# A change to a kernel

A Trainium2 kernel in raw Bass. Each change is traced through the code before it is run; then its result is given, and at the end why.

## The inputs

From the reference program:

~~~python
kernel_name = 'mk_conv_preact_d2_conv_nchw32_f63137'
_drawn_inputs = setup_inputs
def setup_inputs(seed: int = 0):
    np.random.seed(seed)
    _w = jnp.asarray
    def _rec_inputs():
        import jax
        import jax.numpy as jnp
        _gk = jax.random.key(seed)
        x = 7.22e-05 + 1 * jax.random.normal(jax.random.fold_in(_gk, 1), (4, 32, 256, 256), jnp.float32)
        return x
    x = _rec_inputs()
    def _L0_conv_setup():
        import jax, jax.numpy as jnp
        import numpy as np
        PI = np.pi
        EPS_A = 0.0001
        def _frft_1d(x, a):
            a = jnp.clip(a, EPS_A, 2.0 - EPS_A)
            N = x.shape[-1]
            x = jnp.fft.ifftshift(x, axes=-1)
            alpha = a * PI / 2.0
            tan_a2 = jnp.tan(a * PI / 4.0)
            sin_a = jnp.sin(alpha)
            n = jnp.arange(N, dtype=jnp.float32) - N // 2
            c1 = jnp.exp(-1j * PI * n ** 2 * tan_a2 / N)
            c2 = jnp.exp(-1j * PI * n ** 2 / (N * sin_a))
            y = jnp.fft.ifft(jnp.fft.fft(x * c1, axis=-1) * c2, axis=-1)
            y = y * c1 / jnp.sqrt(jnp.abs(sin_a) + 1e-12)
            return jnp.fft.fftshift(y, axes=-1)
        def _frft2d(x, ax, ay):
            y = _frft_1d(x, ay)
            y = jnp.swapaxes(_frft_1d(jnp.swapaxes(y, -1, -2), ax), -1, -2)
            return y
        key = jax.random.key(seed)
        kx, = jax.random.split(key, 1)
        B, C, H, W = (4, 32, 256, 256)
        x = jax.random.normal(kx, (B, C, H, W), dtype=jnp.float32)
        alpha = jnp.float32(0.5)
        w = jnp.zeros((C, 2 * C), dtype=jnp.float32)
        w = w.at[jnp.arange(C), jnp.arange(C)].set(1.0)
        return {'x': x, 'alpha': alpha, 'w': w}
    _L0_conv_all = _L0_conv_setup()
    _L0_conv_in = {k: v for k, v in _L0_conv_all.items() if k in ('alpha', 'w', )}
    del _L0_conv_all
    def _L1_conv_setup():
        import jax, jax.numpy as jnp
        import numpy as np
        key = jax.random.key(seed)
        k1, k2 = jax.random.split(key)
        x = jax.random.normal(k1, (8, 32, 252, 252), dtype=jnp.float32)
        weight = jax.random.normal(k2, (32, 32, 5, 5), dtype=jnp.float32)
        return {'x': x, 'weight': weight}
    _L1_conv_all = _L1_conv_setup()
    _L1_conv_in = {k: v for k, v in _L1_conv_all.items() if k in ('weight', )}
    del _L1_conv_all
    return {
        "x": x,
        "L0_conv_alpha": _L0_conv_in["alpha"],
        "L0_conv_w": _L0_conv_in["w"],
        "L1_conv_weight": _L1_conv_in["weight"],
    }
def setup_inputs(seed=0):
    import zlib
    import numpy as np
    out = dict(_drawn_inputs(seed))
    spreads = {}
    factors = {}
    for name, (base, spread) in spreads.items():
        noise = np.random.default_rng([zlib.crc32(name.encode()), seed]).standard_normal(out[name].shape)
        drawn = base * np.exp(spread * noise) if base else spread * noise
        out[name] = jnp.asarray(drawn.astype(out[name].dtype))
    for name, factor in factors.items():
        out[name] = (out[name] * factor).astype(out[name].dtype)
    return out
~~~

## The kernel

This version passes the check below. Parts that the changes do not touch are left out, as marked.

~~~python
from contextlib import ExitStack
import numpy as np
import concourse.bass as bass
from concourse import mybir
P = 128
F32 = mybir.dt.float32
F16 = mybir.dt.float16
I32 = mybir.dt.int32
ALU = mybir.AluOpType
ACT = mybir.ActivationFunctionType
AX_X = mybir.AxisListType.X
PI = float(np.float32(np.pi))
# ... lines 13 to 15 left out
TWO_PI_A = 6.28125
TWO_PI_B = float(np.float32(2 * np.pi - TWO_PI_A))
TWO_PI_C = float(np.float32(2 * np.pi - TWO_PI_A - np.float64(np.float32(2 * np.pi - TWO_PI_A))))
# ... lines 19 to 24 stand in the diff
    B, C, H, W = x.shape
    Q = P // C
# ... lines 27 to 64 stand in the diff
        quadm = sb("quadm", [P, P])
        ones = sb("ones", [P, P])
        tiny = sb("tiny", [P, 1])
# ... lines 68 to 70 left out
        res = sb("res", [P, 4, 2, W])
# ... lines 72 to 74 left out
        convw_raw = sq[:, :].rearrange("p a b c w -> p (a b c w)")[:, 0:3 * KT * P]\
# ... lines 76 to 82 left out
        outs = sb("outs", [P, 2, 2, W])
        ang_s = sb("ang_s", [P, 3, 3])
        sc = sb("sc", [P, 16])
        bst1 = sb("bst1", [P, C, 6])
        mv1 = sb("mv1", [P, NPAIR, 2])
        gn1 = sb("gn1", [P, 6, NPAIR])
        bst2 = sb("bst2", [P, NBLK, 6])
        gn2 = sb("gn2", [P, 16])
# ... lines 91 to 96 left out
        S = {n: ctx.enter_context(nc.semaphore(n)) for n in names}
        raw_in = [S["raw_in0"], S["raw_in1"]]
        res_in = [S[f"res_in{i}"] for i in range(4)]
        x1_out = [S[f"x1_out{i}"] for i in range(4)]
        st_in = [S["st_in0"], S["st_in1"]]
        first_in = [S["first_in0"], S["first_in1"]]
        cv_out = [S["cv_out0"], S["cv_out1"]]
        x_rows = x.rearrange("b c (k p) w -> b p c k w", p=P)
        x_stat = x.rearrange("b c (p r) w -> b p c (r w)", p=P)
# ... lines 106 to 114 stand in the diff
        class Pair:
# ... lines 116 to 125 stand in the diff
            for u in range(15, n + 3):
                ahead(u - 15)
                step(u, u % 4, {HALF - 1: Pair(HALF - 2, 0, HALF // 2 - 1, 1), HALF + 1: Pair(HALF - 1, 1, HALF // 2 - 1, 1)}.get(u))
# ... lines 129 to 143 stand in the diff
                return pair.c + (HALF // 2 * self.h + 1)
            def ended(self, u, pair):
                if not self.conv:
# ... lines 147 to 168 left out
        GCOL = ((0, 0, EW), (3 * EW, 1, OW))
        def gcol_part(j):
            base, first, n = GCOL[j]
            part = parts[:, j, :].rearrange("p (i n) -> p i n", i=2)[:, :, first:first + n]
# ... lines 173 to 178 left out
        block = ctx.enter_context(nc.Block())
        @block.sync
        def _(sp):
# ... lines 182 to 194 left out
            def load_raw(hf, g, k, free=False):
                if not free:
                    wait(sp, "raw_n", hf.pairs + g - 1)
                sp.dma_start(raw[:, k, :, :, :], x_rows[bass.ds(hf.b, 1), :, bass.ds(2 * g, 2), :, :]
                             .rearrange("b p c k w -> (b p) c k w")).then_inc(raw_in[k], 16)
            sp.wait_ge(S["primed"], 1)
            for g in range(C // 4):
                if g >= 2:
                    wait(sp, "st1_done", 4 * (g - 1))
                sp.dma_start(four_channels(g % 2), x_stat[0, :, 4 * g:4 * g + 4, :]).then_inc(first_in[g % 2], 16)
# ... lines 205 to 245 stand in the diff
                load_raw(hf, 0, 0, free=True)
            def ahead(hf, k):
                if hf and k in (1, 2):
                    load_raw(hf, k + 1, k - 1)
            def half(hf):
# ... lines 251 to 255 left out
                        load_raw(hf, 2 * i + (k + 4), k)
                if hf.h == 0 and hf.conv:
                    start_conv(b - 1)
# ... lines 259 to 265 stand in the diff
                    if e is not None:
                        load_chunk(b - 1, e)
                    if hf.stat(u) is not None:
                        load_stats(b + 1, u - 3)
# ... lines 270 to 279 stand in the diff
                            store_out(b - 1, c, k)
                    if isinstance(u, int) and u == 2 and after(hf):
                        pre(after(hf))
                walk(sp, step, hf.n, lambda k: None, lambda k: ahead(after(hf), k))
            def last():
# ... lines 285 to 287 left out
                with sp.Fori(0, HALF // 2 - 1) as i:
                    for e, buf in enumerate((x1t, x1t_more)):
                        load_chunk(B - 1, 2 * i + (e + 2), buf, 2)
                        for k in range(2):
                            store_out(B - 1, 2 * i + e, k)
                for e in (HALF - 2, HALF - 1):
# ... lines 294 to 300 stand in the diff
            batches(sp, half, last)
        @block.gpsimd
        def _(pool):
# ... lines 304 to 307 left out
            nc.gpsimd.memset(Gmid[:, :], 0.0).then_inc(S["setup_p"], 1)
            pool.wait_ge(S["gcol_hi"], 1)
            for j in range(2):
                part, hi, lo = gcol_part(j)
                ins = nc.gpsimd.tensor_tensor(lo, part, hi, ALU.subtract)
            ins.then_inc(S["gcol_lo"], 1)
# ... lines 314 to 332 left out
            def half(hf):
# ... lines 334 to 341 left out
                def step(u, s, pair):
                    if hf.has(u):
                        n = hf.blocks(u)
                        pool.wait_ge(S["sq_done"], hf.first + u + 1)
                        nc.gpsimd.tensor_tensor(sq[:, s % 2, 0, 0:n], sq[:, s % 2, 0, 0:n], sq[:, s % 2, 1, 0:n], ALU.add)\
                            .then_inc(S["sum_done"], 1)
                    if hf.has(u - 1):
                        v, t, m = u - 1, (s + 3) % 4, hf.blocks(u - 1)
                        pool.wait_ge(S["rec_done"], hf.first + v + 1)
                        nc.gpsimd.tensor_tensor(ang[:, t, 0:m], trf[:, t, 0:m, 0, :], sq[:, t % 2, 0, 0:m], ALU.mult)\
                            .then_inc(S["u_done"], 1)
                    if hf.has(u):
                        pool.wait_ge(S["r_done"], hf.first + u + 1)
                        nc.gpsimd.tensor_tensor(sq[:, s % 2, 0, 0:n], sq[:, s % 2, 1, 0:n], mag[:, s, 0:n], ALU.add)\
                            .then_inc(S["d_done"], 1)
                    e = hf.next_chunk(pair, 0)
                    if e is not None:
                        chunk_differences(hf.b - 1, e)
                    e = hf.next_chunk(pair, 1)
                    if e is not None:
                        chunk_lo(hf.b - 1, e, 1 - pair.k)
# ... lines 363 to 377 left out
        def _(act):
            A = nc.scalar
# ... lines 380 to 384 left out
            for j in range(2):
                part, hi, lo = gcol_part(j)
                ins = A.copy(hi, part)
            ins.then_inc(S["gcol_hi"], 1)
            act.wait_ge(S["gcol_lo"], 1)
            for j in range(2):
                _, hi, lo = gcol_part(j)
                for im, to in zip((hi[:, 1, :], lo[:, 1, :]), minus_im(j)):
                    ins = A.activation(to, im, ACT.Copy, scale=-1.0)
# ... lines 394 to 397 left out
            def root_of_variance2(cb):
                act.wait_ge(S["gn2_v"], cb * 4 + 3)
                A.activation(gn2[:, 5:6], gn2[:, 4:5], ACT.Sqrt).then_inc(S["gn2_a"], 1)
            def pair_hi(hf, g, k):
                wait(act, "raw_n", hf.pairs + g + 1)
                A.copy(split[:, k, 0], fold[:, k % 2]).then_inc(S["raw_hi"], 1)
            def normalise(hf, g, k):
                act.wait_ge(S["link1"], (hf.b + 1) * LINKS1)
                act.wait_ge(raw_in[k], (hf.pairs + g) * 8 + (16 - 8 * k))
                A.activation(raw[:, k, 1], raw[:, k, 1], ACT.Identity, bias=gn1[:, 5, bass.ds(g, 1)],
                             scale=gn1[:, 4, bass.ds(g, 1)]).then_inc(S["norm_done"], 1)
            def chunk_hi(cb, e, k, buf=x1t):
                act.wait_ge(S["xc_dif"], cb * HALF + e + 1)
# ... lines 411 to 417 stand in the diff
                if hf and k == 0:
                    normalise(hf, 0, 0)
                    normalise(hf, 1, 1)
                    pair_hi(hf, 0, 0)
                if hf and k == 1:
                    pair_hi(hf, 1, 1)
                if hf and k == 2:
                    normalise(hf, 2, 0)
# ... lines 426 to 433 stand in the diff
                    pair_hi(hf, g + AHEAD, (k + AHEAD) % 4)
                    if not isinstance(g, int) or g + AHEAD + 1 < NPAIR:
                        normalise(hf, g + (AHEAD + 1), (k + AHEAD + 1) % 2)
# ... lines 437 to 466 left out
                def step(u, s, pair):
                    c = hf.ended(u, pair)
                    if c is not None:
                        rows_out(hf.b - 1, c, 1)
                    if hf.has(u):
                        n = hf.blocks(u)
                        act.wait_ge(S["s2_mm"], hf.first + u + 1)
                        k = 2 * (s % 2)
                        A.copy(odd[:, s % 2, 0:n, :], psum[:, k:k + n, 2 * EW:512])
                        A.copy(trf[:, s, 0:n, :, 0:EW:EW - 1], psum[:, k:k + n, 0:2 * EW]
                               .rearrange("p j (i w) -> p j i w", i=2)[:, :, :, 0:EW:EW - 1]).then_inc(S["odd_done"], 1)
                    angle(u, s)
                    e = hf.next_chunk(pair, 1)
                    if e is not None:
                        chunk_hi(hf.b - 1, e, 1 - pair.k)
                    roots(u, s)
                    if pair is not None and hf.conv and pair.j:
                        rows_out(hf.b - 1, pair.c + HALF // 2 * hf.h, 0)
                def start(k):
                    if k == 2 and hf.h == 1 and hf.stats:
                        root_of_variance1(hf.b + 1)
# ... lines 488 to 504 left out
        def _(dve):
            V = nc.vector
            chain = [0]
            def link(ins):
                chain[0] += 1
                ins.then_inc(S["link"], 1)
                dve.wait_ge(S["link"], chain[0])
# ... lines 512 to 539 left out
            link(V.reciprocal(sc[:, 4:5], acc[:, 2:3]))
            link(V.tensor_tensor(sc[:, 5:6], acc[:, 1:2], sc[:, 4:5], ALU.mult))
            link(V.tensor_scalar(sc[:, 6:7], acc[:, 0:1], float(W), None, ALU.mult))
# ... lines 543 to 549 stand in the diff
            link(V.tensor_scalar(th[:, 0:2], th[:, 0:2], sc[:, 5:6], 1.0 / W, ALU.mult, ALU.mult))
            link(V.tensor_scalar(th[:, 4:260], th[:, 4:260], sc[:, 5:6], 1.0 / W, ALU.mult, ALU.mult))
            link(V.tensor_scalar(th[:, 2:4], th[:, 2:4], sc[:, 7:8], None, ALU.mult))
# ... lines 553 to 560 left out
            V.tensor_scalar(kk, kk, -1.0, HALF_PI, ALU.mult, ALU.add).then_inc(S["setup_v"], 1)
# ... lines 562 to 564 left out
            for t in range(2):
                for k in range(2):
                    V.tensor_scalar(kern[:, t, k, 0:256], dft[:, t, k, :], cos_[:, 2 + k:3 + k], None, ALU.mult)
                    ins = V.tensor_scalar(kern[:, t, k, 256:512], dft[:, t, k, :], sc[:, 10 + k:11 + k], None, ALU.mult)
# ... lines 569 to 580 left out
            for j, (t0, t1, ur, ui, gr, gi) in enumerate(work):
                V.tensor_scalar(t0, psum[:, j, 0:256], sc[:, 12 + j // 2:13 + j // 2], None, ALU.mult)
                ins = V.tensor_scalar(t1, psum[:, j, 0:256], sc[:, 14 + j // 2:15 + j // 2], None, ALU.mult)
            link(ins)
            for j, (t0, t1, ur, ui, gr, gi) in enumerate(work):
                V.scalar_tensor_tensor(ur, psum[:, j, 256:512], sc[:, 14 + j // 2:15 + j // 2], t0, ALU.mult, ALU.add)
                ins = V.scalar_tensor_tensor(ui, psum[:, j, 256:512], sc[:, 12 + j // 2:13 + j // 2], t1,
                                             ALU.mult, ALU.subtract)
            link(ins)
            for t0, t1, ur, ui, gr, gi in work:
# ... lines 591 to 593 left out
                ins = V.tensor_tensor(t0, ur, rs, ALU.mult)
            link(ins)
            for t0, t1, ur, ui, gr, gi in work:
                V.tensor_tensor(gr, gr, t1, ALU.add)
                ins = V.tensor_tensor(gi, gi, t0, ALU.subtract)
            ins.then_inc(S["parts_done"], 1)
            dve.wait_ge(S["parts_done"], 1)
# ... lines 601 to 616 stand in the diff
                    dve.wait_ge(st_in[k], (b - 1) * (16 * NPAIR) + 16 * p + 16)
                    V.bn_stats(bst1[:, bass.ds(2 * p + k, 1), :].rearrange("p c s -> p (c s)"), stat_in[:, k, :])\
                        .then_inc(S["st1_done"], 1)
            def link1(ins, b, n):
                ins.then_inc(S["link1"], 1)
                dve.wait_ge(S["link1"], b * LINKS1 + n)
            mean, var, w0, w1 = (gn1[:, n, :] for n in range(4))
            def spread1(b):
                dve.wait_ge(S["st1_done"], (b + 1) * C + PRIME["st1_done"])
                V.memset(gn1[:, 2:4, :], 0.0)
                for g in range(NPAIR):
                    ins = V.bn_aggr(mv1[:, g, :], bst1[:, 2 * g:2 * g + 2, :].rearrange("p c s -> p (c s)"))
                ins.then_inc(S["st1_v"], 1)
            def mean1(b):
# ... lines 631 to 633 left out
                V.tensor_tensor(w0, w0, w0, ALU.mult).then_inc(S["st1_v"], 1)
            def scale1(b):
# ... lines 636 to 641 left out
                link1(V.reciprocal(w0, w1), b, 3)
                link1(V.tensor_tensor(w0, w0, var, ALU.mult), b, 4)
# ... lines 644 to 650 stand in the diff
            mean1(0)
            scale1(0)
            def link2(ins, b, n):
                ins.then_inc(S["link2"], 1)
                dve.wait_ge(S["link2"], b * LINKS2 + n)
            def fold_pair(hf, g, k):
                dve.wait_ge(S["link1"], (hf.b + 1) * LINKS1)
                dve.wait_ge(raw_in[k], (hf.pairs + g) * 8 + (16 - 8 * k))
                V.tensor_scalar(raw[:, k, 0], raw[:, k, 0], gn1[:, 4, bass.ds(g, 1)], gn1[:, 5, bass.ds(g, 1)],
                                ALU.mult, ALU.add).then_inc(S["norm_own"], 1)
                wait(dve, "raw_lo", hf.pairs + g - 1)
# ... lines 662 to 668 left out
                V.tensor_copy(e[:, :, :, 0].rearrange("p f n -> p n f"), a[:, :, 0:P + 1:P]).then_inc(S["raw_n"], 1)
# ... lines 670 to 672 left out
            def normalise_x1(cb, e, buf=x1t, loads=None):
                dve.wait_ge(S["xc_in" if buf is x1t else "xc_more_in"], (cb * HALF + e + 1 if loads is None else loads) * 16)
                V.tensor_scalar(buf[:, 0:CB, 1:1 + W], buf[:, 0:CB, 1:1 + W], gn2[:, 11:12], gn2[:, 12:13],
                                ALU.mult, ALU.add).then_inc(S["xc_pad"], 1)
                dve.wait_ge(S["xc_pad"], cb * HALF + e + 1)
# ... lines 678 to 681 left out
            def add_middle(cb, c):
                dve.wait_ge(S["cv_mm"], cb * (3 * HALF) + 3 * c + 2)
                for k in range(2):
                    wait(dve, "cv_part", cb * NOUT + 2 * c + (k + 1))
                    V.scalar_tensor_tensor(outs[:, k], psum[:, 6, :].rearrange("p (j w) -> p j w", j=2), gn2[:, 9:10],
# ... lines 687 to 699 stand in the diff
                dve.wait_ge(S["gn2_v"], b * 4 + 2)
                V.scalar_tensor_tensor(gn2[:, 4:5], sums2[:, 2:3], EPS, gn2[:, 3:4], ALU.add, ALU.add)\
                    .then_inc(S["gn2_v"], 1)
# ... lines 703 to 727 stand in the diff
                V.tensor_scalar(convw[:, 0], convw_raw[:, :, :, :], gn2[:, 14:15], None, ALU.mult)\
                    .then_inc(S["w_ready"], 1)
                wait(dve, "w_ready", b * 2 + 1)
                V.scalar_tensor_tensor(convw[:, 1], convw_raw[:, :, :, :], gn2[:, 14:15], convw[:, 0],
                                       ALU.mult, ALU.subtract).then_inc(S["w_ready"], 1)
            def half(hf):
# ... lines 734 to 743 stand in the diff
                        product_lo(2 * g + e, (2 * k + e) % 4)
                parts = {1: mean2, 3: var2, 4: scale2, 5: factor2} if hf.h == 0 and hf.conv else {}
# ... lines 746 to 760 left out
                def step(u, s, pair):
                    c = hf.ended(u, pair)
                    if c is not None:
                        add_middle(b - 1, c)
                    if hf.has(u):
                        n, k = hf.blocks(u), 2 * (s % 2)
                        dve.wait_ge(S["odd_done"], hf.first + u + 1)
                        ev = psum[:, k:k + n, 0:2 * EW].rearrange("p j (i w) -> p j i w", i=2)[:, :, :, 1:EW - 1]
                        od = odd[:, s % 2, 0:n, :].rearrange("p j (i w) -> p j i w", i=2)
                        V.tensor_tensor(trf[:, s, 0:n, :, 1:EW - 1], ev, od, ALU.add)
                        V.tensor_tensor(trf[:, s, 0:n, :, W - 1:EW - 1:-1], ev, od, ALU.subtract).then_inc(S["y_free"], 1)
                    if hf.has(u - 1):
                        v, t, m = u - 1, (s + 3) % 4, hf.blocks(u - 1)
                        d = sq[:, t % 2, 0, 0:m]
                        dve.wait_ge(S["d_done"], hf.first + v + 1)
                        V.reciprocal(d, d).then_inc(S["rec_done"], 1)
                    if hf.has(u - 2):
                        v, t, m = u - 2, (s + 2) % 4, hf.blocks(u - 2)
                        dve.wait_ge(S["sgn_done"], hf.first + v + 1)
                        V.scalar_tensor_tensor(ang[:, t, 0:m], ang[:, t, 0:m], float(np.pi / 4), trf[:, t, 0:m, 1, :],
# ... lines 781 to 792 stand in the diff
                        for e in range(m):
                            V.bn_stats(bst2[:, bass.ds(2 * v + (e + 2 * HALF * hf.h), 1), :].rearrange("p c s -> p (c s)"),
                                       res[:, t, e, :]).then_inc(S["st2_done"], 1)
                    if hf.stat(u) is not None:
                        pair_stats(b + 1, u - 3)
                    e = hf.next_chunk(pair, 0)
                    if e is not None:
                        normalise_x1(b - 1, e)
                def start(k):
                    if hf.h == 1 and hf.stats:
                        (spread1, mean1, scale1)[k](b + 1)
# ... lines 804 to 820 left out
        def _(pe):
            T = nc.tensor
            pe.wait_ge(S["g_ready"], 1)
            for j, r, tables in ((0, 0, (0,)), (1, 0, (1,)), (2, 1, (0, 1))):
                terms = [(t, k) for t in tables for k in range(2)]
                for t, k in terms:
                    ins = T.matmul(psum[:, j, :], dft[:, t, k, P * r:P * r + P], kern[:, t, k, :],
                                   start=(t, k) == terms[0], stop=(t, k) == terms[-1])
            ins.then_inc(S["setup_mm"], 1)
            def sum1(b, n):
# ... lines 831 to 834 left out
                else:
                    T.matmul(sums1_sq, ones[:, :], gn1[:, 2, :], start=True, stop=True).then_inc(S["st1_p"], 1)
            def sum2(cb, n):
                pe.wait_ge(S["gn2_v"], cb * 4 + (1, 2, 4)[n])
                to, by, of = ((sums2[:, 0:2], quadm, gn2[:, 0:2]), (sums2[:, 2:3], quadm, gn2[:, 7:8]),
# ... lines 840 to 846 stand in the diff
                wait(pe, "xc_lo", cb * HALF + chunk + 1)
                passes = [(kx, xt, wt) for kx in range(KT) for xt, wt in ((0, 0), (1, 0), (0, 1))]
                cut = len(passes) // 2
                for n, mine in ((0, passes), (1, passes[:cut])) if j == 0 else ((1, passes[cut:]), (2, passes)):
                    if n == 0:
                        wait(pe, "cv_part", cb * NOUT + 2 * chunk - 1)
                    if n == 1 and j == 0:
                        wait(pe, "cv_free", cb * NOUT + 2 * chunk)
                    if n == 2:
                        wait(pe, "cv_part", cb * NOUT + 2 * chunk)
                    blocks = (slice(0, 6, 5), slice(1, 4, 2), slice(2, 5, 2))[n]
                    for kx, xt, wt in mine:
                        ins = T.matmul(psum[:, 5 + n, :], convw[:, wt, (0, 2, 1)[n], kx, :],
                                       conv_in[:, k, xt, blocks, 4 - kx:4 - kx + W],
                                       start=(kx, xt, wt) == passes[0], stop=(kx, xt, wt) == passes[-1])
# ... lines 862 to 869 stand in the diff
                    first = not isinstance(hf.first, int) or hf.first > 0
                    if first and s == 0:
                        wait(pe, "y_free", hf.first)
                    if first and s == 2:
                        pe.wait_ge(S["x1_done"], hf.first)
                    if s >= 2 and hf.conv:
                        wait(pe, "cv_free", (b - 1) * NOUT + HALF * hf.h)
                    if sums is not None:
                        sum2(b - 1, sums)
                    for f in range(2):
# ... lines 880 to 882 left out
                        for kb in range(NB):
                            for xt, gt in ((0, 0), (0, 1), (1, 0)):
                                ins = T.matmul(psum[:, 2 * s + f, :].rearrange("p (i r) -> p i r", i=2)[:, :, 0:R],
# ... lines 886 to 928 left out
                def step(u, s, pair):
                    if isinstance(u, int) and u == 0:
                        wait(pe, "s1_free", hf.chans + C)
                    def part():
                        if pair is not None and hf.conv:
                            conv_part(b - 1, pair.c + HALF // 2 * hf.h, pair.k, pair.j)
                    early = isinstance(u, int) and u in (0, HALF + 1)
                    if early:
                        part()
                    if hf.has(u):
                        transform(u, s, hf.blocks(u))
                    if hf.has(u - 3):
                        mix(u - 3, (s + 1) % 4, hf.blocks(u - 3))
                    if not early:
                        part()
                def start(k):
                    if k and hf.h == 1 and hf.stats:
                        sum1(b + 1, k - 1)
# ... lines 947 to 958 left out
def kernel(**inputs):
# ... lines 960 to 963 left out
    B, C, H, W = x.shape
    Q = P // C
    w0 = np.asarray(inputs["L0_conv_w"])
    w1 = np.asarray(inputs["L1_conv_weight"])
    KT = w1.shape[-1]
# ... lines 969 to 985 stand in the diff
    frq = (n - W // 2).astype(np.float64) ** 2
    grid_sq = np.concatenate([pos.reshape(2, P).T, frq.reshape(2, P).T, np.tile(pos, (P, 1))], axis=1).astype(np.float32)
# ... lines 988 to 996 left out
    args.append(nc.dram_tensor("x1_dram", (B, P, H // Q + 1, W), f32, kind="Internal").ap())
# ... lines 998 to 1000 left out
~~~

## The check

Each version is built for the chip and then run in the instruction-level simulator with its race detector on. The run must end, and the outputs must be finite and agree with the reference within bounds. A version can fail by a data race, a semaphore race, a deadlock, NaN or inf, wrong values, a read of memory that it has not written, or a refusal by the build. The simulator fills memory that was never written with NaN and refuses most reads of bytes that still belong to an earlier tile.

## Change 1, to the kernel above

~~~diff
--- before.py
+++ after.py
@@ -19,6 +19,7 @@
 ROUND = 12582912.0
 X_SCALE = 64.0
 G_SCALE = 4096.0
+ROW_SCALE = 64.0
 W_SCALE = 128.0
 EPS = 1e-5
 def frft_conv_kernel(nc, x, alpha, grid_sq, dft_cos, dft_sin, mix_w, conv_w, tap, quad_mean, out, x1_dram):
@@ -27,38 +28,38 @@
     NPAIR = C // 2
     NB = H // P
     EW, OW = W // 2 + 1, W // 2 - 1
-    NBLK = H // Q + 1
-    NUNIT = NBLK // 2 + 1
+    NBLK = H // Q
+    NUNIT = NBLK // 2
     HALF = NUNIT // 2
-    ROWS = (HALF * 2 * Q, HALF * 2 * Q + Q)
-    RMAX = ROWS[1]
-    EXT = H + 4
+    R = HALF * 2 * Q
     WP = W + 4
     KT = 5
     NOUT = H // Q // 2
     AHEAD = 3
     LINKS1 = 10
-    LINKS2 = 15
+    LINKS2 = 14
+    RES_IN = (19, 16, 16, 16)
+    X1_OUT = (14, 8, 8, 10)
     CB = 5
-    assert P == Q * C and NB == 2 and NBLK == 65 and NUNIT == 33 and NOUT == 2 * HALF
+    assert P == Q * C and NB == 2 and NBLK == 64 and NUNIT == 32 and NOUT == 2 * HALF
     with ExitStack() as ctx:
         def sb(name, shape, dt=F32):
             return ctx.enter_context(nc.sbuf_tensor(name, shape, dt))
         psum = ctx.enter_context(nc.psum_tensor("psum", [P, 8, 512], F32))
-        arena = sb("arena", [P, 8 * RMAX * C // 2])
+        arena = sb("arena", [P, 8 * R * C // 2])
         Zflat = arena[:, :].bitcast(F16).rearrange("p (l n) -> p l n", l=8)
-        Z = arena[:, :].bitcast(F16).rearrange("p (t k r c) -> p t k r c", t=2, k=4, c=C)
+        Z = arena[:, :].bitcast(F16).rearrange("p (t k j c q) -> p t k j c q", t=2, k=4, c=C, q=Q)
         dft = arena[:, 0:1024].rearrange("p (s k m) -> p s k m", s=2, k=2)
         kern = arena[:, 1024:3072].rearrange("p (s k n) -> p s k n", s=2, k=2)
         part_tmp = arena[:, 3072:6144].rearrange("p (i n) -> p i n", n=256)
         parts = arena[:, 6144:7680].rearrange("p (j n) -> p j n", j=3)
         g_sum = arena[:, 7680:8192]
         grid = arena[:, 8192:8712].rearrange("p (i n) -> p i n", i=2)
-        Zmid = sb("Zmid", [P, RMAX * C], F16)
-        Grow = sb("Grow", [P, 2, NB, 2, EXT], F16)
+        Zmid = sb("Zmid", [P, R * C], F16)
+        Grow = sb("Grow", [P, 2, NB, 2, H], F16)
         Gcol = sb("Gcol", [P, 2, 3 * (EW + OW)], F16)
         Gmid = sb("Gmid", [P, 2 * EW], F16)
-        neg_mid = sb("neg_mid", [1, 2, EW], F16)
+        mid = sb("mid", [1, 2, 3, EW], F16)
         mixw = sb("mixw", [P, 2, P])
         convw = sb("convw", [P, 2, 3, KT, P], F16)
         tapm = sb("tapm", [P, 2, P])
@@ -106,9 +107,12 @@
         sums1 = psum[:, 4, 192:192 + 2 * NPAIR]
         sums1_sq = psum[:, 4, 224:224 + NPAIR]
         sums2 = psum[:, 5, 240:244]
-        def rows_of(s, n):
-            return psum[:, 2 * s:2 * s + 2, :].rearrange("p j (i r) -> p (j i) r", i=2)[:, :, 0:n]
-        PRIME = {"raw_n": 2, "raw_lo": 2, "s1_free": 4, "y_free": 2, "cv_free": 2, "cv_part": 2, "cv_out0": 64, "cv_out1": 64,
+        def rows_of(s):
+            return psum[:, 2 * s:2 * s + 2, :].rearrange("p f (i r) -> p (f i) r", i=2)[:, :, 0:R]\
+                .rearrange("p k (j q) -> p k j q", q=Q)
+        def z_rows(t, c):
+            return Z[:, t, :, :, bass.ds(c, 1), :].rearrange("p k j c q -> p k j (c q)")
+        PRIME = {"raw_n": 2, "raw_lo": 2, "s1_free": 4, "y_free": 2, "cv_free": 2, "cv_part": 2, "cv_out0": 32, "cv_out1": 32,
                  "st1_done": 2, "xc_lo": 1, "w_ready": 1, "x1_out0": 16, "x1_out1": 16, "x1_out2": 16, "x1_out3": 16}
         def wait(eng, name, n):
             eng.wait_ge(S[name], n + PRIME.get(name, 0))
@@ -116,10 +120,13 @@
             def __init__(self, p, j, c, k):
                 self.p, self.j, self.c, self.k = p, j, c, k
         def walk(eng, step, n, start, ahead):
-            for u, pair in ((0, Pair(0, 0, 0, 0)), (1, None), (2, Pair(1, 1, 0, 0))):
-                start(u)
+            for u, pair in ((0, Pair(0, 0, 0, 0)), (1, None), (2, Pair(1, 1, 0, 0)), (3, Pair(2, 0, 1, 1))):
+                if u < 3:
+                    start(u)
                 step(u, u, pair)
-            with eng.Fori(0, 3) as i:
+            for u in range(4, 7):
+                step(u, u % 4, Pair(u - 1, (u - 1) % 2, (u - 1) // 2, (u - 1) // 2 % 2))
+            with eng.Fori(1, 3) as i:
                 for q in range(4):
                     step(4 * i + (q + 3), (q + 3) % 4,
                          Pair(4 * i + (q + 2), q % 2, 2 * i + (1 + q // 2), (1 + q // 2) % 2))
@@ -129,15 +136,14 @@
         class Half:
             def __init__(self, b, h, conv, stats):
                 self.b, self.h, self.conv, self.stats = b, h, conv, stats
-                self.n = HALF + h
+                self.n = HALF
                 self.first = b * NUNIT + HALF * h
                 self.pairs = (b * 2 + h) * NPAIR
                 self.chans = (b * 2 + h) * C
-                self.rows = ROWS[h]
             def has(self, v):
                 return not isinstance(v, int) or 0 <= v < self.n
             def blocks(self, v):
-                return 1 if isinstance(v, int) and v == HALF else 2
+                return 2
             def next_chunk(self, pair, j):
                 if pair is None or not self.conv or pair.j != j or (self.h and isinstance(pair.c, int) and pair.c == HALF // 2 - 1):
                     return None
@@ -205,41 +211,63 @@
             sp.wait_ge(S["g_ready"], 2)
             sp.wait_ge(S["setup_p"], 1)
             for r, (t, im) in enumerate(((0, 0), (0, 0), (1, 0), (0, 1), (0, 1), (1, 1))):
-                first = neg_mid[0:1, t, :] if im else Grow[0:1, t, 1, 0, 1:1 + EW]
-                second = Grow[0:1, t, 1, 0 if im else 1, 1:1 + EW]
-                sp.dma_start(Gmid[r:r + 1, 0:EW], first).then_inc(S["mid_in"], 16)
-                sp.dma_start(Gmid[r:r + 1, EW:2 * EW], second).then_inc(S["mid_in"], 16)
+                sp.dma_start(Gmid[r:r + 1, 0:EW], mid[0:1, t, 2 * im, :]).then_inc(S["mid_in"], 16)
+                sp.dma_start(Gmid[r:r + 1, EW:2 * EW], mid[0:1, t, 1 - im, :]).then_inc(S["mid_in"], 16)
+            def is_first(hf, u):
+                return hf.h == 0 and isinstance(u, int) and u == 0
             def load_res(hf, u, s):
                 b, h = hf.b, hf.h
-                per = 9 if s == 0 else 8
-                wait(sp, f"x1_out{s}", b * (16 * per) + 64 * h + 4 * (u - s))
-                for q in range(Q):
-                    row = 8 * u + (q - 1 + 8 * HALF * h)
-                    if isinstance(u, int) and u == 0 and h == 0 and q == 0:
-                        rows = x[bass.ds(b, 1), :, 1:4:2, :]
-                    elif isinstance(u, int) and u == HALF:
-                        r = [H - 1, H - 2, H - 3, 2][q]
-                        rows = x[bass.ds(b, 1), :, r:r + 1, :]
-                    else:
-                        rows = x[bass.ds(b, 1), :, bass.ds(row, 2, step=4), :]
-                    sp.dma_start(res[C * q:C * q + C, s, 0:hf.blocks(u), :], rows.rearrange("b c r w -> (b c) r w"))\
-                      .then_inc(res_in[s], 16)
+                past = 64 * h + 4 * (u - s)
+                if not is_first(hf, u):
+                    past = past + 16 * (X1_OUT[s] - 8) * (s == 0)
+                wait(sp, f"x1_out{s}", b * (16 * X1_OUT[s]) + past)
+                if is_first(hf, u):
+                    for q in range(Q):
+                        n = (q - 1) % H
+                        sp.dma_start(res[q::Q, s, 0, :], x[bass.ds(b, 1), :, n:n + 1, :].rearrange("b c r w -> (b c) (r w)"))\
+                            .then_inc(res_in[s], 16)
+                    sp.dma_start(res[:, s, 1, :], x[bass.ds(b, 1), :, Q - 1:2 * Q - 1, :].rearrange("b c q w -> (b c) q w"))\
+                        .then_inc(res_in[s], 16)
+                else:
+                    for j in range(2):
+                        sp.dma_start(res[:, s, j, :], x[bass.ds(b, 1), :, bass.ds(8 * u + (8 * HALF * h + Q * j - 1), Q), :]
+                                     .rearrange("b c q w -> (b c) q w")).then_inc(res_in[s], 16)
+            def store_x1(hf, v, t):
+                b = hf.b
+                sp.wait_ge(S["x1_done"], hf.first + v + 1)
+                if not is_first(hf, v):
+                    sp.dma_start(x1_dram[bass.ds(b, 1), :, bass.ds(2 * v + 2 * HALF * hf.h, 2), :]
+                                 .rearrange("b p j w -> (b p) j w"), res[:, t, :, :]).then_inc(x1_out[t], 16)
+                else:
+                    sp.dma_start(x1_dram[bass.ds(b, 1), :, 1:2, :].rearrange("b p j w -> (b p) j w"), res[:, t, 1:2, :])\
+                        .then_inc(x1_out[t], 16)
+                def row(block, q, j, of):
+                    sp.dma_start(x1_dram[bass.ds(b, 1), q::Q, block:block + 1, :].rearrange("b c j w -> (b c) (j w)"),
+                                 res[of::Q, t, j, :]).then_inc(x1_out[t], 16)
+                if is_first(hf, v):
+                    for q in range(1, Q):
+                        row(0, q, 0, q)
+                    row(0, 0, 0, 2)
+                    row(NBLK, 0, 0, 0)
+                    row(NBLK, 3, 0, 3)
+                if hf.h == 1 and isinstance(v, int) and v == HALF - 1:
+                    row(NBLK, 1, 1, 3)
+                    row(NBLK, 2, 1, 2)
             def load_chunk(cb, e, buf=x1t, ring=1):
                 wait(sp, "xc_lo", cb * HALF + e + (1 - ring))
                 sp.dma_start(buf[:, 0:CB, 1:1 + W], x1_dram[bass.ds(cb, 1), :, bass.ds(4 * e, CB), :]
                              .rearrange("b p j w -> (b p) j w")).then_inc(S["xc_in" if buf is x1t else "xc_more_in"], 16)
             def store_out(cb, c, k):
                 wait(sp, "cv_free", cb * NOUT + 2 * c + (k + 1))
-                for q in range(Q):
-                    sp.dma_start(out[bass.ds(cb, 1), :, bass.ds(16 * c + (4 * k + q), 2, step=8), :]
-                                 .rearrange("b c r w -> (b c) r w"), outs[C * q:C * q + C, k, :, :])\
-                      .then_inc(cv_out[k], 16)
+                for j in range(2):
+                    sp.dma_start(out[bass.ds(cb, 1), :, bass.ds(16 * c + (8 * j + 4 * k), Q), :]
+                                 .rearrange("b c q w -> (b c) q w"), outs[:, k, j, :]).then_inc(cv_out[k], 16)
             def load_weights(cb):
                 sp.wait_ge(S["u_done"], (cb + 1) * NUNIT)
                 sp.dma_start(convw_raw[:, 0:2], conv_w).then_inc(S["w_in"], 16)
             def start_conv(cb):
                 for s in range(4):
-                    wait(sp, f"x1_out{s}", (cb + 1) * (16 * (9 if s == 0 else 8)))
+                    wait(sp, f"x1_out{s}", (cb + 1) * (16 * X1_OUT[s]))
                 load_chunk(cb, 0)
             def pre(hf):
                 load_raw(hf, 1, 1)
@@ -259,7 +287,7 @@
                 load_res(hf, 0, 0)
                 sp.wait_ge(S["s1_free"], hf.chans + C + 4)
                 for r, (t, ri) in enumerate(((0, 0), (1, 0), (0, 0), (0, 1), (1, 1), (0, 1))):
-                    sp.dma_start(Zmid[r:r + 1, 0:hf.rows * C], Zflat[0:1, 4 * t + 2 + ri, 0:hf.rows * C])\
+                    sp.dma_start(Zmid[r:r + 1, :], Zflat[0:1, 4 * t + 2 + ri, :])\
                       .then_inc(S["zmid_in"], 16)
                 def step(u, s, pair):
                     e = hf.next_chunk(pair, 0)
@@ -270,10 +298,7 @@
                     if hf.has(u - 1) and not (isinstance(u, int) and u == 1):
                         load_res(hf, u - 1, (s + 3) % 4)
                     if hf.has(u - 3):
-                        v, t, m = u - 3, (s + 1) % 4, hf.blocks(u - 3)
-                        sp.wait_ge(S["x1_done"], hf.first + v + 1)
-                        sp.dma_start(x1_dram[bass.ds(b, 1), :, bass.ds(2 * v + 2 * HALF * hf.h, m), :]
-                                     .rearrange("b p j w -> (b p) j w"), res[:, t, 0:m, :]).then_inc(x1_out[t], 16)
+                        store_x1(hf, u - 3, (s + 1) % 4)
                     c = hf.ended(u, pair)
                     if c is not None:
                         for k in range(2):
@@ -294,7 +319,7 @@
                     for k in range(2):
                         store_out(B - 1, e, k)
                 for k in range(2):
-                    wait(sp, f"cv_out{k}", B * HALF * 64)
+                    wait(sp, f"cv_out{k}", B * HALF * 32)
             pre(Half(0, 0, False, True))
             for k in range(4):
                 ahead(Half(0, 0, False, True), k)
@@ -411,7 +436,7 @@
                 A.copy(conv_in[:, k, 0], buf[:, :, :]).then_inc(S["xc_hi"], 1)
             def rows_out(cb, c, k):
                 act.wait_ge(S["cv_mm"], cb * (3 * HALF) + 3 * c + (2 * k + 1))
-                wait(act, f"cv_out{k}", cb * (HALF * 64) + c * 64)
+                wait(act, f"cv_out{k}", cb * (HALF * 32) + c * 32)
                 A.activation(outs[:, k, :, :], psum[:, 5 + 2 * k, :].rearrange("p (j w) -> p j w", j=2),
                              ACT.Identity, bias=gn2[:, 8:9], scale=gn2[:, 9:10]).then_inc(S["cv_part"], 1)
             def ahead(hf, k):
@@ -426,8 +451,7 @@
             def half(hf):
                 def product_hi(c, s):
                     act.wait_ge(S["s1_mm"], hf.chans + c + 1)
-                    A.activation(Z[:, 0, :, 0:hf.rows, bass.ds(c, 1)].rearrange("p k r c -> p k (r c)"),
-                                 rows_of(s, hf.rows), ACT.Copy, scale=1.0 / G_SCALE).then_inc(S["z_hi"], 1)
+                    A.activation(z_rows(0, c), rows_of(s), ACT.Copy).then_inc(S["z_hi"], 1)
                 def pair(g, k):
                     for e in range(2):
                         product_hi(2 * g + e, (2 * k + e) % 4)
@@ -543,7 +567,7 @@
             link(V.reciprocal(sc[:, 7:8], sc[:, 6:7]))
             link(V.tensor_scalar(sc[:, 8:9], acc[:, 0:1], 1e-12, None, ALU.add))
             link(V.reciprocal(sc[:, 9:10], sc[:, 8:9]))
-            link(V.tensor_scalar(mixw[:, 0, :], mixw[:, 0, :], sc[:, 9:10], 1.0 / (X_SCALE * G_SCALE), ALU.mult, ALU.mult))
+            link(V.tensor_scalar(mixw[:, 0, :], mixw[:, 0, :], sc[:, 9:10], 1.0 / (ROW_SCALE * G_SCALE), ALU.mult, ALU.mult))
             link(V.tensor_scalar(mixw[:, 1, :], mixw[:, 1, :], -2.0 / float(np.pi), None, ALU.mult))
             th, kk = grid[:, 0, :], grid[:, 1, :]
             link(V.tensor_scalar(th, th, PI, None, ALU.mult))
@@ -601,16 +625,17 @@
             link(V.tensor_tensor(g_sum, parts[:, 0, :], parts[:, 1, :], ALU.add))
             rows = [full.rearrange("p (i n) -> p i n", i=2) for full in (g_sum, parts[:, 2, :])]
             for j in range(2):
-                ins = V.tensor_copy(Grow[:, 0, j, :, 1:1 + H], rows[j])
+                V.tensor_scalar(Grow[:, 0, j, :, 1:H], rows[j][:, :, 0:H - 1], ROW_SCALE / G_SCALE, None, ALU.mult)
+                V.tensor_scalar(Grow[:, 0, j, :, 0:1], rows[j][:, :, H - 1:H], ROW_SCALE / G_SCALE, None, ALU.mult)
+            link(V.tensor_copy(mid[0:1, 0, 0:2, :], rows[1][0:1, :, 0:EW]))
+            V.tensor_tensor(mid[0:1, 1, 0:2, :], rows[1][0:1, :, 0:EW], mid[0:1, 0, 0:2, :], ALU.subtract)
+            for j in range(2):
+                V.scalar_tensor_tensor(Grow[:, 1, j, :, 1:H], rows[j][:, :, 0:H - 1], ROW_SCALE / G_SCALE,
+                                       Grow[:, 0, j, :, 1:H], ALU.mult, ALU.subtract)
+                ins = V.scalar_tensor_tensor(Grow[:, 1, j, :, 0:1], rows[j][:, :, H - 1:H], ROW_SCALE / G_SCALE,
+                                             Grow[:, 0, j, :, 0:1], ALU.mult, ALU.subtract)
             link(ins)
-            for j in range(2):
-                ins = V.tensor_tensor(Grow[:, 1, j, :, 1:1 + H], rows[j], Grow[:, 0, j, :, 1:1 + H], ALU.subtract)
-            link(ins)
-            for to, of in ((0, 2), (H + 1, H - 1), (H + 2, H - 2), (H + 3, 3)):
-                for t in range(2):
-                    V.tensor_copy(Grow[:, t, :, :, to:to + 1], Grow[:, t, :, :, of:of + 1])
-            V.tensor_scalar(neg_mid[0:1, :, :], Grow[0:1, :, 1, 1, 1:1 + EW], -1.0, None, ALU.mult)\
-                .then_inc(S["g_ready"], 1)
+            V.tensor_scalar(mid[0:1, :, 2, :], mid[0:1, :, 1, :], -1.0, None, ALU.mult).then_inc(S["g_ready"], 1)
             first_stats(range(3, C // 4))
             def pair_stats(b, p):
                 for k in range(2):
@@ -644,7 +669,7 @@
                 link1(V.tensor_tensor(w0, w0, w1, ALU.add), b, 5)
                 link1(V.tensor_scalar(w0, w0, 0.5, None, ALU.mult), b, 6)
                 link1(V.reciprocal(w0, w0), b, 7)
-                link1(V.tensor_scalar(gn1[:, 4, :], w0, X_SCALE, None, ALU.mult), b, 8)
+                link1(V.tensor_copy(gn1[:, 4, :], w0), b, 8)
                 link1(V.tensor_tensor(w0, mean, gn1[:, 4, :], ALU.mult), b, 9)
                 V.tensor_scalar(gn1[:, 5, :], w0, -1.0, None, ALU.mult).then_inc(S["link1"], 1)
             spread1(0)
@@ -687,13 +712,12 @@
                                            outs[:, k], ALU.mult, ALU.add).then_inc(S["cv_free"], 1)
             def spread2(b):
                 dve.wait_ge(S["st2_done"], (b + 1) * NBLK)
-                link2(V.tensor_copy(bst2[0:C, 0, :], bst2[0:C, NBLK - 1, :]), b, 1)
                 V.memset(gn2[:, 4:8], 0.0)
-                V.bn_aggr(gn2[:, 0:2], bst2[:, 0:NBLK - 1, :].rearrange("p j s -> p (j s)")).then_inc(S["gn2_v"], 1)
+                V.bn_aggr(gn2[:, 0:2], bst2[:, :, :].rearrange("p j s -> p (j s)")).then_inc(S["gn2_v"], 1)
             def mean2(b):
                 dve.wait_ge(S["gn2_p"], b * 3 + 1)
-                link2(V.tensor_copy(gn2[:, 2:4], sums2[:, 0:2]), b, 2)
-                link2(V.tensor_tensor(gn2[:, 6:7], gn2[:, 0:1], gn2[:, 2:3], ALU.subtract), b, 3)
+                link2(V.tensor_copy(gn2[:, 2:4], sums2[:, 0:2]), b, 1)
+                link2(V.tensor_tensor(gn2[:, 6:7], gn2[:, 0:1], gn2[:, 2:3], ALU.subtract), b, 2)
                 V.tensor_tensor(gn2[:, 7:8], gn2[:, 6:7], gn2[:, 6:7], ALU.mult).then_inc(S["gn2_v"], 1)
             def var2(b):
                 dve.wait_ge(S["gn2_p"], b * 3 + 2)
@@ -703,25 +727,25 @@
             def scale2(b):
                 dve.wait_ge(S["gn2_a"], b + 1)
                 dve.wait_ge(S["gn2_v"], b * 4 + 3)
-                link2(V.reciprocal(gn2[:, 6:7], gn2[:, 5:6]), b, 4)
-                link2(V.tensor_tensor(gn2[:, 6:7], gn2[:, 6:7], gn2[:, 4:5], ALU.mult), b, 5)
-                link2(V.tensor_tensor(gn2[:, 6:7], gn2[:, 6:7], gn2[:, 5:6], ALU.add), b, 6)
-                link2(V.tensor_scalar(gn2[:, 10:11], gn2[:, 6:7], 0.5, None, ALU.mult), b, 7)
+                link2(V.reciprocal(gn2[:, 6:7], gn2[:, 5:6]), b, 3)
+                link2(V.tensor_tensor(gn2[:, 6:7], gn2[:, 6:7], gn2[:, 4:5], ALU.mult), b, 4)
+                link2(V.tensor_tensor(gn2[:, 6:7], gn2[:, 6:7], gn2[:, 5:6], ALU.add), b, 5)
+                link2(V.tensor_scalar(gn2[:, 10:11], gn2[:, 6:7], 0.5, None, ALU.mult), b, 6)
                 V.tensor_tensor(wmax[:, 1:2], wmax[:, 0:1], gn2[:, 10:11], ALU.add).then_inc(S["gn2_v"], 1)
-                link2(V.reciprocal(gn2[:, 7:8], gn2[:, 10:11]), b, 8)
-                link2(V.tensor_scalar(gn2[:, 11:12], gn2[:, 7:8], X_SCALE, None, ALU.mult), b, 9)
-                link2(V.scalar_tensor_tensor(gn2[:, 12:13], gn2[:, 2:3], -1.0, gn2[:, 11:12], ALU.mult, ALU.mult), b, 10)
+                link2(V.reciprocal(gn2[:, 7:8], gn2[:, 10:11]), b, 7)
+                link2(V.tensor_scalar(gn2[:, 11:12], gn2[:, 7:8], X_SCALE, None, ALU.mult), b, 8)
+                link2(V.scalar_tensor_tensor(gn2[:, 12:13], gn2[:, 2:3], -1.0, gn2[:, 11:12], ALU.mult, ALU.mult), b, 9)
                 dve.wait_ge(S["w_in"], (b + 2) * 16)
                 V.scalar_tensor_tensor(convw_raw[:, 0:2, 3, :], tapm[:, :, :], gn2[:, 10:11], convw_raw[:, 0:2, 3, :],
                                        ALU.mult, ALU.add).then_inc(S["link2"], 1)
             def factor2(b):
                 dve.wait_ge(S["gn2_p"], b * 3 + 3)
                 link2(V.tensor_scalar(gn2[:, 13:14].bitcast(I32), sums2[:, 3:4].bitcast(I32), 0x7F800000, None,
-                                      ALU.bitwise_and), b, 12)
+                                      ALU.bitwise_and), b, 11)
                 V.tensor_copy(gn2[:, 8:9], gn2[:, 2:3])
                 V.tensor_scalar(gn2[:, 9:10], gn2[:, 13:14], 1.0 / (W_SCALE * X_SCALE), None, ALU.mult)
-                link2(V.reciprocal(gn2[:, 14:15], gn2[:, 13:14]), b, 13)
-                link2(V.tensor_tensor(convw_raw[:, 2], convw_raw[:, 0], convw_raw[:, 1], ALU.add), b, 14)
+                link2(V.reciprocal(gn2[:, 14:15], gn2[:, 13:14]), b, 12)
+                link2(V.tensor_tensor(convw_raw[:, 2], convw_raw[:, 0], convw_raw[:, 1], ALU.add), b, 13)
                 V.tensor_scalar(gn2[:, 14:15], gn2[:, 14:15], W_SCALE, None, ALU.mult).then_inc(S["link2"], 1)
             def weights(b):
                 dve.wait_ge(S["link2"], (b + 1) * LINKS2)
@@ -734,10 +758,7 @@
                 b = hf.b
                 def product_lo(c, s):
                     dve.wait_ge(S["z_hi"], hf.chans + c + 1)
-                    V.scalar_tensor_tensor(Z[:, 1, :, 0:hf.rows, bass.ds(c, 1)].rearrange("p k r c -> p k (r c)"),
-                                           rows_of(s, hf.rows), 1.0 / G_SCALE,
-                                           Z[:, 0, :, 0:hf.rows, bass.ds(c, 1)].rearrange("p k r c -> p k (r c)"),
-                                           ALU.mult, ALU.subtract).then_inc(S["s1_free"], 1)
+                    V.tensor_tensor(z_rows(1, c), rows_of(s), z_rows(0, c), ALU.subtract).then_inc(S["s1_free"], 1)
                 def pair(g, k):
                     fold_pair(hf, g + AHEAD, (k + AHEAD) % 2)
                     for e in range(2):
@@ -781,12 +802,12 @@
                                                ALU.subtract, ALU.mult).then_inc(S["ang_done"], 1)
                     if hf.has(u - 3):
                         v, t, m = u - 3, (s + 1) % 4, hf.blocks(u - 3)
-                        per = 9 if t == 0 else 8
                         dve.wait_ge(S["mix_mm"], hf.first + v + 1)
+                        more = 128 * hf.h + 16 * (RES_IN[t] - 16)
                         if isinstance(v, int):
-                            dve.wait_ge(res_in[t], b * (64 * per) + 256 * hf.h + 64 * (v // 4 + 1))
+                            dve.wait_ge(res_in[t], b * (16 * RES_IN[t]) + 32 * (v // 4 + 1) + more)
                         else:
-                            dve.wait_ge(res_in[t], b * (64 * per) + 256 * hf.h + 16 * v + (64 - 16 * t))
+                            dve.wait_ge(res_in[t], b * (16 * RES_IN[t]) + 8 * v + (32 - 8 * t + more))
                         V.tensor_tensor(res[:, t, 0:m, :], psum[:, 4, 0:256 * m].rearrange("p (j w) -> p j w", j=m),
                                         res[:, t, 0:m, :], ALU.add).then_inc(S["x1_done"], 1)
                         dve.wait_ge(S["x1_done"], hf.first + v + 1)
@@ -840,7 +861,7 @@
                               (sums2[:, 3:4], ones, wmax[:, 1:2]))[n]
                 T.matmul(to, by[:, :], of, start=True, stop=True).then_inc(S["gn2_p"], 1)
             def sum2_read(cb, n):
-                name, value = (("link2", cb * LINKS2 + 2), ("gn2_v", cb * 4 + 3), ("link2", cb * LINKS2 + 12))[n]
+                name, value = (("link2", cb * LINKS2 + 1), ("gn2_v", cb * 4 + 3), ("link2", cb * LINKS2 + 11))[n]
                 pe.wait_ge(S[name], value)
             def conv_part(cb, chunk, k, j):
                 wait(pe, "w_ready", cb * 2 + 2)
@@ -862,8 +883,7 @@
                     if n != 1 or j == 1:
                         ins.then_inc(S["cv_mm"], 1)
             def half(hf):
-                b, R = hf.b, hf.rows
-                first_row = ROWS[0] * hf.h
+                b, first_row = hf.b, R * hf.h
                 def channel(c, k, e, sums=None):
                     s = (2 * k + e) % 4
                     wait(pe, "s1_free", hf.chans + c - 3)
@@ -969,17 +989,17 @@
     mix_w = np.zeros((P, 2, P), w0.dtype)
     for q in range(Q):
         for part in range(2):
-            mix_w[q * C:(q + 1) * C, part, q * C:(q + 1) * C] = w0[:, part * C:(part + 1) * C].T
+            mix_w[q::Q, part, q::Q] = w0[:, part * C:(part + 1) * C].T
     conv_w = np.zeros((P, 2, KT, P), w1.dtype)
     tap = np.zeros((P, 2, P), np.float32)
     for q in range(Q):
         for ky in range(KT):
             kb, qi = divmod(q + 4 - ky, Q)
             for kx in range(KT):
-                conv_w[qi * C:(qi + 1) * C, kb, kx, q * C:(q + 1) * C] = w1[:, :, ky, kx].T
+                conv_w[qi::Q, kb, kx, q::Q] = w1[:, :, ky, kx].T
         kb, qi = divmod(q + 1, Q)
-        tap[qi * C:(qi + 1) * C, kb, q * C:(q + 1) * C] = np.eye(C, dtype=np.float32)
-    group = (np.arange(P) % C) // 2
+        tap[qi::Q, kb, q::Q] = np.eye(C, dtype=np.float32)
+    group = np.arange(P) // (2 * Q)
     quad_mean = ((group[:, None] == group[None, :]) / (2.0 * Q)).astype(np.float32)
     n = np.arange(W)
     pos = np.minimum(n, W - n).astype(np.float64) ** 2
~~~

### Trace

**Step 1. Hunks in order.**
- Constants: `ROW_SCALE` is new; NBLK 65→64, NUNIT 33→32, R=128; LINKS2 15→14; `RES_IN`, `X1_OUT` are new. `arena`, `Zmid`, `Grow` shrink. `Z` becomes (t k j c q). `mid` replaces `neg_mid`.
- `rows_of`, `z_rows`, and PRIME for `cv_out` 64→32.
- `walk`: u=3..6 are peeled.
- `Half`: 16 units in both halves, always 2 blocks.
- sync: Gmid sources, `load_res`, `store_x1`, `store_out`, `start_conv`, the Zmid load.
- scalar: `cv_out` counts, `product_hi` unscaled.
- vector: mixw scale, Grow/mid build, gn1 unscaled, link2 renumbering, `product_lo`, `res_in` waits.
- tensor: `sum2_read`, `first_row`.
- host: partition order q*C+c becomes c*Q+q.

**Step 2. Row geometry.** Grow column n now holds row n-1, with column 0 holding row 255. Block k, lane q is therefore row 4k+q-1, except that block 0 lane 0 is row 255. The old table needed row -1 := row 1 and block 64 := rows 255, 254, 253, 2 (`r = [H - 1, H - 2, H - 3, 2][q]`).
- `row(0, q, 0, q)` for q=1..3 stores rows 0, 1, 2. `row(0, 0, 0, 2)` stores row 1. `row(NBLK, 0, 0, 0)` stores row 255 and `row(NBLK, 3, 0, 3)` row 2.
- The last unit holds blocks 62 and 63; lanes 3 and 2 of block 63 are rows 254 and 253, put in lanes 1 and 2 of block 64.

All 65 blocks that the conv reads (e=15 reads 60..64) are written.

**Step 3. Residual rows.** The first unit loads n=(q-1)%256 = 255, 0, 1, 2 for block 0, then `Q - 1:2 * Q - 1` = rows 3..6 for block 1. Unit 1 starts at 8-1=7. In the second half u=15, j=1 starts at 120+128+4-1=251 and ends at 254, which is inside x.

**Step 4. `res_in` counts.** Is 19 right? Slot 0 has 8 units per batch: 5 DMAs once, then 2 each, so 5+14=19; other slots 16. Wait for v=0, h=0: 32+48=80=5·16. Loop v=4: 32+(32-0+48)=112=7·16. For v=15, h=1, t=3: 32·4+128=256=16·16. The counts meet every load of the slot so far and none beyond.

**Step 5. `x1_out` counts.** The first unit stores 1+3+1+1+1=7; slot 0 is 7+7=14. Slot 3 adds two at the last unit: 10. The load of unit 4 waits 16+96=112=7·16, the full first store. Unit 0 of h=1 waits 64+96=160=10·16: 7 plus three units. Slot 3 in h=1 waits 64 plus the batch base 160b. `start_conv` waits the whole `X1_OUT[s]` per slot, including block 64.

Could the load of unit 4 overrun `bn_stats` of unit 0? At u=4 sync waits for unit 1's `x1_done` before the load at u=5. VectorE is strict FIFO per the Trainium skill's PSUM page, and unit 1's add is issued behind unit 0's statistics. A completed later add therefore closes this overrun.

**Step 6. `walk`.** u=3 gives Pair(2,0,1,1), as the old i=0, q=0 trip. u=4 gives (3,1,1,1), u=5 (4,0,2,0), u=6 (5,1,2,0): all as before. `Fori(1, 3)` covers u=7..14, then 15..18. `is_first` for the store needs v=0 as an int; u=3 supplies it. `ahead` gets 0..3, as the initial `for k in range(4)` also does. The bodies of `ended` and `stat`, which now see ints 3..6, are left out.

**Step 7. Z layout.** Each l holds 4096 halves = 32·32·4. `z_rows(t, c)` is [P, 4, 32, 4] with strides 4096, 128, 1; `rows_of` is [P, 4, 32, 4] over two banks. Is a third free dimension legal for `V.tensor_tensor`? The unchanged `ev`/`od` add already has j, i, w on three operands. Only one input is PSUM, and the outputs are fp16 in SBUF. A 128-column block is then (c q), matching partition 4c+q. The transform's operand lines are left out.

**Step 8. Scales.** Formerly (64x)(4096G)/4096 = 64xG. Now x·(4096G·64/4096) = 64xG with no scale in `product_hi`. mixw divides by 64·4096 as before. x near 1 split into fp16 leaves a low part near 2^-12, whose absolute rounding is about 2^-25, harmless.

**Step 9. Grow and mid.** `link` on the mid copy precedes both readers of hi; FIFO completion puts the two Grow hi writes before that copy. The lo of `mid` is written before the final STT, whose `link` precedes the negation. Then `g_ready` rises, and sync waits for 2 before reading `mid`. Index `2 * im` gives re or -im; `1 - im` gives im or re, as the old table. `mid` stays at G_SCALE, as Gcol does. Chain still has two links.

**Step 10. Second norm.** The copy of block 64's statistics is gone because block 0 lane 0 is row 255 itself. 64 groups equal the `st2_done` count per batch. link2: mean2 1,2; scale2 3..9, then a tap increment 10; factor2 11..13, then 14=LINKS2. `sum2_read` uses 1 and 11, the renumbered reads of sums2. gn1's link1 still reaches 10.

**Step 11. Conv output.** Two DMAs per (c, k) give 32; 16 chunks per batch give HALF·32, and prime 32 matches `rows_out`. Row 16c+8j+4k+q equals the old mapping. Host `w0`, conv, tap use `[q::Q]`; `group = p // 8` groups two channels of four lanes. All agree with c*Q+q.

**Step 12. DMA shapes.** `res[:, s, j, :]` is [128, 256], its DRAM side [32, 4, 256]; `store_out` does the same in reverse. Element order agrees, since partition is 4c+q. The SBUF side steps partitions only in dim 0, as the skill's DMA page requires; `res[q::Q]` also steps dim 0 only. Whether the builder insists on equal shapes is not shown. No printed line turns that into a refusal.

**Step 13. Weighing.** No race, miscount or wrong row follows from the printed lines. The riskiest new access is the split store of the first unit, closed by `wait(sp, f"x1_out{s}", (cb + 1) * (16 * X1_OUT[s]))`. The remaining risk is a build refusal over unequal DMA shapes, or left-out lines; the forecast is a pass.

Verdict before the run: it passes the check (chance of passing: 77 in 100).

### Result

The version passed the check. It also gave the right result on a Trainium2 chip.

## Why change 1 passed

A near version deadlocked:

~~~text
DeadlockException: Deadlock detected!
simulate(): machine quiescent with 11 timeline(s) still parked — deadlock:
  Core 0: SP waits for an instruction of its own.
  The program has branches, so an instruction said to be still to come may never run.
  Core 0: SP is stuck at I-18053 (FusedRegOps, just before kernel.py:230): x1_out0 (Sem145) is 32 and must be >= 128. SP I-204 (DMACopy, kernel.py:236) adds 16 on each pass of its loop, and SP is stuck in that loop at I-18053; 11 more instructions would add to it.
[cut]
~~~

From that version to this one:

~~~diff
--- before.py
+++ after.py
@@ -121,8 +121,11 @@
                 self.p, self.j, self.c, self.k = p, j, c, k
         def walk(eng, step, n, start, ahead):
-            for u, pair in ((0, Pair(0, 0, 0, 0)), (1, None), (2, Pair(1, 1, 0, 0))):
-                start(u)
+            for u, pair in ((0, Pair(0, 0, 0, 0)), (1, None), (2, Pair(1, 1, 0, 0)), (3, Pair(2, 0, 1, 1))):
+                if u < 3:
+                    start(u)
                 step(u, u, pair)
-            with eng.Fori(0, 3) as i:
+            for u in range(4, 7):
+                step(u, u % 4, Pair(u - 1, (u - 1) % 2, (u - 1) // 2, (u - 1) // 2 % 2))
+            with eng.Fori(1, 3) as i:
                 for q in range(4):
                     step(4 * i + (q + 3), (q + 3) % 4,
~~~

The change hangs on one Python test: `return hf.h == 0 and isinstance(u, int) and u == 0`. `store_x1` must see the first unit as an integer to issue its seven stores into `x1_out0`; the matching `load_res` wait always counts seven. `store_x1` runs at `u - 3`, so step 3 must be unrolled. The peeled `(3, Pair(2, 0, 1, 1))` does that, and steps 4 to 6 are unrolled so that `eng.Fori(1, 3)` still starts on a group of four.

The near version ran step 3 inside `eng.Fori(0, 3)`. There `v` is a loop expression, `is_first` is false, and the generic single store runs. The semaphore held prime 16 + 16 = 32, the printed value. The load of unit 4 waits for 16 + 96 = 112, plus prime 16 = 128, the other printed value. Sync issues all stores itself, so it parks on its own later instruction, as "SP waits for an instruction of its own" says, and the other timelines stay parked too. With the peel, 16 + 7·16 = 128 is met. The rule, that a wait must count the increments really issued, comes from code and message.

The trace in hindsight. Step 6 decided it: "`is_first` for the store needs v=0 as an int; u=3 supplies it", with step 5's 7·16 = 112.

Step 8, "low part near 2^-12, whose absolute rounding is about 2^-25": half a spacing there is 2^-24 just below 2^-12 and 2^-23 just above.

Step 9, "the two Grow hi writes": the loop issues four, two per `j`.

Step 13 names `start_conv`'s wait as the closing line; the hazard the near version hit is closed by the peel.

The result settles step 12's doubt about unequal DMA shapes: the builder accepted them. Steps 6 and 7 left `ended`, `stat` and the transform operands to left-out lines; the passing run shows no fault there.

To carry over. When a loop body picks a special case with `isinstance(u, int)`, check that the special unit's trip is unrolled in every use, lagged ones such as `u - 3` included, and recount each wait against the increments that the chosen branch issues.
